# A change to a kernel

A Trainium2 kernel in raw Bass. Each change is traced through the code before it is run; then its result is given, and at the end why.

## The inputs

From the reference program:

~~~python
kernel_name = 'mk_recurrent_d1_jaxref_r8_6560c7'
~~~

The reference program's inputs, by name, type and shape:

~~~text
L0_attn_x: float32 [8, 512, 128]
L0_attn_Wq: float32 [8, 128, 128]
L0_attn_bq: float32 [8, 128]
L0_attn_Wk: float32 [8, 128, 128]
L0_attn_bk: float32 [8, 128]
L0_attn_Wv: float32 [8, 128, 128]
L0_attn_bv: float32 [8, 128]
L0_attn_Wo: float32 [8, 128, 128]
L0_attn_bo: float32 [8, 128]
L0_attn_g1: float32 [8, 128]
L0_attn_be1: float32 [8, 128]
L0_attn_g2: float32 [8, 128]
L0_attn_be2: float32 [8, 128]
L0_attn_W1: float32 [8, 128, 512]
L0_attn_c1: float32 [8, 512]
L0_attn_W2: float32 [8, 512, 128]
L0_attn_c2: float32 [8, 128]
L0_attn_gf: float32 [128]
L0_attn_bef: float32 [128]
L0_ffn_ln_g: float32 [128]
L0_ffn_ln_b: float32 [128]
L0_ffn_bn_g: float32 [128]
L0_ffn_bn_b: float32 [128]
L0_ffn_bn_mean: float32 [128]
L0_ffn_bn_var: float32 [128]
L0_ffn_Wr: float32 [128, 8]
L0_ffn_br: float32 [8]
L0_ffn_W_down: float32 [8, 128, 64]
L0_ffn_b_down: float32 [8, 64]
L0_ffn_W_up: float32 [8, 64, 128]
L0_ffn_b_up: float32 [8, 128]
~~~

## The kernel

This version passes the check below. Parts that the changes do not touch are left out, as marked.

~~~python
import concourse.bass as bass
from concourse import mybir
from contextlib import ExitStack
P = 128
EPS = 1e-5
DEN_EPS = 1e-6
def build(nc, x, Wq, bq, Wk, bk, Wv, bv, Wo, bo, g1, be1, g2, be2, W1, c1, W2, c2, gf, bef,
          ln_g, ln_b, bn_g, bn_b, bn_mean, bn_var, Wr, br, W_down, b_down, W_up, b_up, out):
    F32 = mybir.dt.float32
    F32R = mybir.dt.float32r
    I32 = mybir.dt.int32
    ALU = mybir.AluOpType
    ACT = mybir.ActivationFunctionType
    AX = mybir.AxisListType
    SEQS, S, D = x.shape
    L = Wq.shape[0]
    F = W1.shape[2]
    FC = F // P
    DH = D // 16
    UNITS = L * SEQS
    TT = S // P
# ... lines 22 to 25 left out
    with ExitStack() as ctx:
        def sb(name, shape, dt=F32):
            return ctx.enter_context(nc.sbuf_tensor(name, shape, dt))
# ... lines 29 to 32 left out
        ident = sb("ident", [P, P])
# ... lines 34 to 38 left out
        eps_col = sb("eps_col", [P, 1])
# ... lines 40 to 49 left out
        C_LN_G, C_LN_B, C_BN_G, C_BN_B, C_BN_MEAN, C_BN_VAR, C_GF, C_BEF = range(8)
# ... lines 51 to 54 left out
        z_hi = sb("z_hi", [P, SEQS, S], F32R)
        z_lo = sb("z_lo", [P, SEQS, S], F32R)
# ... lines 57 to 68 left out
        cg2_hi = sb("cg2_hi", [P, D], F32R)
        cg2_lo = sb("cg2_lo", [P, D], F32R)
# ... lines 71 to 86 left out
        c1_f = sb("c1_f", [P, FC])
        colb = sb("colb", [P, FC + 2])
        cb2 = sb("cb2", [P, 1])
# ... lines 90 to 106 left out
        hc2 = sb("hc2", [P, S])
        sq2 = sb("sq2", [P, S])
        sq2_hi = sb("sq2_hi", [P, S], F32R)
        sq2_lo = sb("sq2_lo", [P, S], F32R)
        lnv1 = sb("lnv1", [P, S])
        lnv2 = sb("lnv2", [P, S])
        rstd1 = sb("rstd1", [P, S])
        rstd2 = sb("rstd2", [P, S])
# ... lines 115 to 117 left out
        z2 = sb("z2", [P, S])
        hid = sb("hid", [P, FC, S])
        hid_hi = sb("hid_hi", [P, FC, S], F32R)
        hid_lo = sb("hid_lo", [P, FC, S], F32R)
        kv_ps = [ps(f"kv_ps{i}", [P, TT // 2, 2 * D]) for i in range(2)]
        q_ps = ps("q_ps", [P, S])
        small_ps = ps("small_ps", [P, 512])
        KV_KSUM, KVT, KVO = small_ps[:, 0:P + 1], small_ps[:, 2 * P:3 * P], small_ps[:, 3 * P:4 * P]
        BIAS, COLB = small_ps[:, 0:2 * P], small_ps[:, 2 * P:2 * P + 8]
        att_ps = ps("att_ps", [P, S])
        up_ps = [ps(f"up_ps{i}", [P, S]) for i in range(2)]
        down_ps = ps("down_ps", [P, S])
        names = """const_ready vec_in ffn_vec_in row_in cols_ps cols_ready lv_ready ffn_cols_ps ffn_cols_ready
            bn_stats stats ln_x_s r_x_ready r_x_sq v_xn_ready r_xn_ready r_f_ready
            xn xn_ps xn_hi zf zf_ps zf_fm_s bn_ln bn_rstd bn_chain logit_ps logit softmax_e gate_diag
            gate_ps gate_bc_ready routed expert_in e_down e_hid_s e_up gated
            raw_loaded sp_waited att_fold ffn_fold wqkv_split cg2_split wo_ready w1_split ffnw_split
            attb_ps ffnb_ps attb_ready cb1_ready c1_ready cb2_ready
# ... lines 136 to 142 stand in the diff
        def load_layer(sp, l):
# ... lines 144 to 147 left out
            sp.dma_start(raw_bkv[0:1, 0:D], bk[l:l + 1, :] if isinstance(l, int) else bk[bass.ds(l, 1), :]).then_inc(s["raw_loaded"], 16)
            sp.dma_start(raw_bkv[0:1, D:2 * D], bv[l:l + 1, :] if isinstance(l, int) else bv[bass.ds(l, 1), :]).then_inc(s["raw_loaded"], 16)
# ... lines 150 to 175 left out
        def dve_split_wqkv(dve, l, wait_free):
            dve.wait_ge(s["att_fold"], l * ATT_STEPS + 6)
            if wait_free:
                dve.wait_ge(s["qproj"], l * SEQS)
                dve.wait_ge(s["kvproj"], l * SEQS * 2)
            nc.vector.tensor_copy(wqkv_hi[:, :], fold_att[:, :]).then_inc(s["wqkv_split"], 1)
            dve.wait_ge(s["wqkv_split"], l * 2 + 1)
            nc.vector.tensor_tensor(wqkv_lo[:, :], fold_att[:, :], wqkv_hi[:, :].bitcast(F32),
                                    ALU.subtract).then_inc(s["wqkv_split"], 1)
# ... lines 185 to 214 left out
        def dve_fold_ffn_first(dve, l, wait_free):
# ... lines 216 to 267 left out
        def pe_fold_biases(pe, l, wait_free):
# ... lines 269 to 289 left out
        e_hid = sb("e_hid", [HID + 1, 2, S])
# ... lines 291 to 293 left out
        r_x = sb("r_x", [P, SEQS * TT])
# ... lines 295 to 301 stand in the diff
        bn_v = sb("bn_v", [P, 2])
# ... lines 303 to 308 left out
        CONSTS = 14
# ... lines 310 to 318 stand in the diff
                if b % 2 == 0:
                    dve.wait_ge(x_in[b // 2], 16)
                for t in range(TT):
                    nc.vector.bn_stats(st[:, b * TT + t, :], x_tm[:, b, t, :]).then_inc(s["bn_stats"], 1)
            for i in range(b0 * TT, b1 * TT):
                dve.wait_ge(s["bn_stats"], i + 1)
                nc.vector.bn_aggr(mv[:, i, :], st[:, i, :]).then_inc(s["stats"], 1)
        def dve_stats_of_xn(dve, g):
            i0, i1 = STATS_GROUPS[g][0] * TT, STATS_GROUPS[g][1] * TT
            dve.wait_ge(s["r_x_ready"], g + 1)
            nc.vector.tensor_tensor(v_xn[:, i0:i1], r_x[:, i0:i1], r_x[:, i0:i1], ALU.mult).then_inc(s["r_x_sq"], 1)
            dve.wait_ge(s["r_x_sq"], g + 1)
            nc.vector.tensor_tensor(v_xn[:, i0:i1], v_xn[:, i0:i1], mv[:, i0:i1, 1], ALU.mult).then_inc(s["v_xn_ready"], 1)
        def dve_r_f(dve, g):
            i0, i1 = STATS_GROUPS[g][0] * TT, STATS_GROUPS[g][1] * TT
            dve.wait_ge(s["r_xn_ready"], g + 1)
            nc.vector.tensor_tensor(r_f[:, i0:i1], r_xn[:, i0:i1], r_x[:, i0:i1], ALU.mult).then_inc(s["r_f_ready"], 1)
        def act_rstd_x(act, g):
            i0, i1 = STATS_GROUPS[g][0] * TT, STATS_GROUPS[g][1] * TT
            act.wait_ge(s["stats"], i1)
            nc.scalar.activation(ln_x[:, i0:i1], mv[:, i0:i1, 1], ACT.Ln, bias=eps_col[:, :]).then_inc(s["ln_x_s"], 1)
            act.wait_ge(s["ln_x_s"], 2 * g + 1)
            nc.scalar.activation(r_x[:, i0:i1], ln_x[:, i0:i1], ACT.Exp, scale=-0.5).then_inc(s["r_x_ready"], 1)
            act.wait_ge(s["v_xn_ready"], g + 1)
# ... lines 343 to 348 stand in the diff
            for t in range(TT):
# ... lines 350 to 373 stand in the diff
                i = b * TT + t
                nc.gpsimd.tensor_scalar(zf_tm[:, b % 2, t * D:(t + 1) * D], x_tm[:, b, t, :], mv[:, i, 0:1],
                                        r_f[:, i:i + 1], ALU.subtract, ALU.mult).then_inc(s["zf"], 1)
        def pe_zf_transpose(pe, b):
            pe.wait_ge(s["zf"], TT * (b + 1))
            if b >= 1:
                pe.wait_ge(s["zf_fm_s"], b)
            else:
                pe.wait_ge(s["ffn_cols_ready"], 1)
            for t in range(TT):
                last = nc.tensor.transpose(down_ps[:, t * P:(t + 1) * P], zf_tm[:, b % 2, t * D:(t + 1) * D], ident[:, :])
            last.then_inc(s["zf_ps"], 1)
        def act_zf_fm(act, b):
            act.wait_ge(s["zf_ps"], b + 1)
            nc.scalar.activation(zf_fm[:, b, :], down_ps[:, :], ACT.Identity,
                                 scale=ffn_cols[:, C_LN_G:C_LN_G + 1], bias=ffn_cols[:, C_LN_B:C_LN_B + 1],
                                 accum_out=zf_sum[:, b:b + 1]).then_inc(s["zf_fm_s"], 1)
# ... lines 391 to 464 left out
        def pe_expert_down(pe, b):
            if b == 0:
                pe.wait_ge(s["expert_in"], SEQS * 64)
            if b >= 2:
                pe.wait_ge(s["e_hid_s"], b - 1)
            if b == 1:
                pe.wait_ge(s["cbf_ready"], 1)
            bank = small_ps if b % 2 else q_ps
            nc.tensor.matmul(bank[0:HID, :], ew_down[:, b, :], zf_fm[:, b, :], start=True, stop=True).then_inc(s["e_down"], 1)
        def dve_expert_relu(dve, b):
            dve.wait_ge(s["e_down"], b + 1)
            if b >= 2:
                dve.wait_ge(s["e_up"], b - 1)
            bank = small_ps if b % 2 else q_ps
            nc.vector.tensor_scalar(e_hid[0:HID, b % 2, :], bank[0:HID, :], eb_down[:, b:b + 1], 0.0,
                                    ALU.add, ALU.max).then_inc(s["e_hid_s"], 1)
        def pe_expert_up(pe, b):
            pe.wait_ge(s["e_hid_s"], b + 1)
            if b >= 2:
                pe.wait_ge(s["gated"], b - 1)
            for t in range(TT):
                last = nc.tensor.matmul(kv_ps[b % 2][:, t // 2, (t % 2) * D:(t % 2 + 1) * D],
                                        e_hid[:, b % 2, t * P:(t + 1) * P], ew_up[:, b, :], start=True, stop=True)
            last.then_inc(s["e_up"], 1)
        def act_expert_silu(act, b):
# ... lines 490 to 492 left out
            nc.scalar.activation(gate_tm[:, b, :, :], kv_ps[b % 2][:, :, :], ACT.Silu,
                                 scale=gate_bc[:, b:b + 1]).then_inc(s["gated"], 1)
        def dve_final_fold_1(dve):
            dve.wait_ge(s["cg2_split"], L * 2)
            nc.vector.tensor_scalar(fold_cg2[:, :], centre[:, :], layer_vecs[:, L, V_G2P:V_G2P + 1], None,
                                    ALU.mult).then_inc(s["fin_fold"], 1)
            dve.wait_ge(s["att_done"], UNITS)
            dve.wait_ge(s["fin_fold"], 1)
            nc.vector.tensor_copy(cg2_hi[:, :], fold_cg2[:, :]).then_inc(s["fin_fold"], 1)
            dve.wait_ge(s["fin_fold"], 2)
            nc.vector.tensor_tensor(cg2_lo[:, :], fold_cg2[:, :], cg2_hi[:, :].bitcast(F32),
                                    ALU.subtract).then_inc(s["fin_fold"], 1)
        def pe_final_bias(pe):
            pe.wait_ge(s["kvo_sb"], UNITS)
            nc.tensor.matmul(COLB[:, 0:1], centre[:, :], layer_vecs[:, L, V_BE2P:V_BE2P + 1],
                             start=True, stop=True).then_inc(s["cbf_ps"], 1)
# ... lines 509 to 531 stand in the diff
            if w >= 2:
                pe.wait_ge(s["fin_ln_s"], w - 1)
            nc.tensor.matmul(fin_var_ps[w % 2][:, :], mean_f32[:, :], fin_sq[:, w % 2, :],
                             start=True, stop=True).then_inc(s["fin_var"], 1)
        def act_final_rstd(act, w):
            act.wait_ge(s["fin_var"], w + 1)
            if w >= 1:
# ... lines 539 to 552 stand in the diff
                                    ffn_cols[:, C_BEF:C_BEF + 1], ALU.mult, ALU.add).then_inc(s["fin_y"], 1)
        def pe_final_transpose(pe, w):
            pe.wait_ge(s["fin_y"], w + 1)
            if w >= 2:
                pe.wait_ge(s["fin_gated"], w - 1)
            for t in range(TT):
                last = nc.tensor.transpose(fin_out_ps[w % 2][:, t * P:(t + 1) * P],
                                           fin_zb[:, w % 2, t * P:(t + 1) * P], ident[:, :])
            last.then_inc(s["fin_out_ps"], 1)
        def dve_final_gate(dve, w):
            dve.wait_ge(s["fin_out_ps"], w + 1)
            nc.vector.tensor_tensor(gate_tm[:, w], fin_out_ps[w % 2][:, :].rearrange("p (t d) -> p t d", d=D), gate_tm[:, w],
                                    ALU.mult).then_inc(s["fin_gated"], 1)
# ... lines 566 to 568 left out
        def three_pass(dst, w_hi, w_lo, a_hi, a_lo, start, stop):
            nc.tensor.matmul(dst, w_hi, a_hi, start=start, stop=False)
            nc.tensor.matmul(dst, w_lo, a_hi, start=False, stop=False)
            return nc.tensor.matmul(dst, w_hi, a_lo, start=False, stop=stop)
        def is_unit(u):
            return not isinstance(u, int) or 0 <= u < UNITS
        def after_first(u):
            return not isinstance(u, int) or u > 0
        def p_is_not(p, n):
            return not isinstance(p, int) or p != n
        def is_layer(l):
# ... lines 580 to 586 stand in the diff
                a_hi, a_lo = z_hi[:, b, t * P:(t + 1) * P], z_lo[:, b, t * P:(t + 1) * P]
                dst = kv_ps[half][:, t % 2, :]
                nc.tensor.matmul(dst, a_hi, wqkv_hi[:, D:3 * D], start=True, stop=False)
                nc.tensor.matmul(dst, a_hi, wqkv_lo[:, D:3 * D], start=False, stop=False)
                last = nc.tensor.matmul(dst, a_lo, wqkv_hi[:, D:3 * D], start=False, stop=True)
            last.then_inc(s["kvproj"], 1)
# ... lines 593 to 597 left out
        def pe_kv_ksum(pe, u, half):
# ... lines 599 to 602 left out
            for t in (2 * half, 2 * half + 1):
                last = nc.tensor.matmul(KV_KSUM, k_phi[:, t, :], kv1[:, t, D:2 * D + 1], start=(t == 0), stop=(t == TT - 1))
            if half == 1:
                last.then_inc(s["kv_ps"], 1)
        def pe_kv_transpose(pe, u):
            pe.wait_ge(s["kvblk"], u + 1)
            nc.tensor.transpose(KVT, kv_blk[:, :], ident[:, :]).then_inc(s["kvt_ps"], 1)
        def pe_kvo_den(pe, u):
# ... lines 611 to 613 left out
            if is_unit(u - 1):
# ... lines 615 to 620 stand in the diff
            pe.wait_ge(s["kvo_sb"], u + 1)
            pe.wait_ge(s["qn"], u + 1)
            nc.tensor.matmul(att_ps[:, :], kvo[:, :], q_n[:, :], start=False, stop=True).then_inc(s["att_done"], 1)
        def pe_var2(pe, u):
            if is_unit(u + 1):
                pe.wait_ge(s["gelu"], (u + 2) * FC - 1)
            pe.wait_ge(s["sq2lo_s"], u + 1)
            nc.tensor.matmul(up_ps[0][:, :], mean_mat[:, :], sq2_hi[:, :], start=True, stop=False)
            nc.tensor.matmul(up_ps[0][:, :], mean_mat[:, :], sq2_lo[:, :], start=False, stop=True).then_inc(s["var2"], 1)
# ... lines 630 to 635 left out
        def pe_up(pe, u, b, chunks):
# ... lines 637 to 644 left out
            for j in chunks:
                if j >= 2:
                    pe.wait_ge(s["gelu"], u * FC + j - 1)
                three_pass(up_ps[j % 2][:, :], w1_hi[:, j * P:(j + 1) * P], w1_lo[:, j * P:(j + 1) * P],
                           z1_hi[:, b % 2, :], z1_lo[:, b % 2, :], True, True).then_inc(s["up"], 1)
        def pe_down(pe, u, b):
            if after_first(u):
                pe.wait_ge(s["hc2_s"], u)
            three_pass(down_ps[:, :], cg1_hi[:, :], cg1_lo[:, :], z1_hi[:, b % 2, :], z1_lo[:, b % 2, :], True, False)
            for j in range(FC):
                pe.wait_ge(s["hid_lo_s"], u * FC + j + 1)
# ... lines 656 to 662 stand in the diff
                if b == 2:
                    pe.wait_ge(s["w1_split"], l * 2 + 2)
                pe_up(pe, p - 2, b, (0, 1))
# ... lines 666 to 686 left out
            if att:
# ... lines 688 to 693 stand in the diff
                pe_down(pe, p - 2, b)
            if att:
                if b == 0:
                    pe.wait_ge(s["cg2_split"], l * 2 + 2)
# ... lines 698 to 728 stand in the diff
                    act.wait_ge(s["z1_s"], p - 1)
                nc.scalar.activation(rstd1[:, :], lnv1[:, :], ACT.Exp, scale=-0.5).then_inc(s["rstd1_s"], 1)
            if att:
                act.wait_ge(s["den_ps"], p + 1)
                nc.scalar.activation(den[:, :], up_ps[1][:, :], ACT.Ln, bias=den_eps_col[:, :]).then_inc(s["den_sb"], 1)
# ... lines 734 to 736 left out
                nc.scalar.activation(rden[:, :], den[:, :], ACT.Exp, scale=-1.0).then_inc(s["rden_s"], 1)
            if proj:
                act.wait_ge(s["kmin"], p + 2)
                if after_first(p + 1):
                    act.wait_ge(s["kphi"], p + 1)
                nc.scalar.activation(k_exp[:, :, :], k_min[:, :, :], ACT.Exp, bias=neg1_col[:, :]).then_inc(s["kexp"], 1)
                act.wait_ge(s["qmin"], p + 2)
                if after_first(p + 1):
                    act.wait_ge(s["qphi"], p + 1)
# ... lines 746 to 758 stand in the diff
                    act.wait_ge(s["cb1_ready"], l + 1)
                if after_first(p):
                    act.wait_ge(s["sq1lo_s"], p)
                nc.scalar.activation(sq1[:, :], att_ps[:, :], ACT.Square, bias=cb1[:, :]).then_inc(s["sq1_s"], 1)
        def dve_kv_bias(dve, u):
            if after_first(u):
                dve.wait_ge(s["kv_ps"], u)
# ... lines 766 to 780 left out
        def dve_k_phi(dve, u, between=None):
# ... lines 782 to 795 left out
        def dve_blocks(dve, u):
            dve.wait_ge(s["kv_ps"], u + 1)
            if after_first(u):
                dve.wait_ge(s["den_ps"], u)
# ... lines 800 to 805 stand in the diff
        def dve_kvt(dve, u):
            dve.wait_ge(s["kvt_ps"], u + 1)
            if after_first(u):
                dve.wait_ge(s["kvo_ps"], u)
            nc.vector.tensor_copy(kvT_blk[:, :], KVT).then_inc(s["kvt_sb"], 1)
        def dve_kvo(dve, u):
            dve.wait_ge(s["kvo_ps"], u + 1)
# ... lines 813 to 829 stand in the diff
                    dve.wait_ge(s["var1"], p - 1)
                nc.vector.tensor_copy(sq1_hi[:, :], sq1[:, :]).then_inc(s["sq1hi_s"], 1)
# ... lines 832 to 844 stand in the diff
            if ffn:
                dve_hid_hi(dve, u, (2,))
            if att:
                dve_kvt(dve, p)
            if ffn:
                dve_hid_hi(dve, u, (3,))
# ... lines 851 to 860 stand in the diff
                dve.wait_ge(s["rstd1_s"], p)
                if after_first(p - 1):
                    dve.wait_ge(s["z1lo_s"], p - 1)
# ... lines 864 to 871 stand in the diff
                dve.wait_ge(s["z1_s"], p)
                if is_unit(p - 3):
                    dve.wait_ge(s["down"], p - 2)
                nc.vector.tensor_copy(z1_hi[:, (b - 1) % 2, :], z1[:, :]).then_inc(s["z1hi_s"], 1)
            if att and b == 0 and folded:
# ... lines 877 to 882 stand in the diff
                    dve.wait_ge(s["att_done"], p)
                nc.vector.tensor_tensor(q_n[:, :], q_phi[:, :], rden[:, :], ALU.mult).then_inc(s["qn"], 1)
# ... lines 885 to 887 left out
            elif att:
# ... lines 889 to 892 left out
            if b == SEQS - 3 and fold:
                dve_fold_att_first(dve, l + 1, True)
                dve_fold_ffn_first(dve, l + 1, True)
            if b == SEQS - 2 and fold:
                dve_split_wqkv(dve, l + 1, True)
            if b == SEQS - 1 and fold and att:
# ... lines 899 to 935 stand in the diff
                def load_x(i):
                    sp.dma_start(x_tm[:, 2 * i:2 * i + 2, :, :], x_dram[:, 2 * i:2 * i + 2]).then_inc(x_in[i], 16)
                load_x(0)
                for i, v in enumerate((bq, bo, g1, be1, g2, be2, c2)):
                    sp.dma_start(vec_rows[i * L:(i + 1) * L, :], v).then_inc(s["vec_in"], 16)
# ... lines 941 to 978 left out
            def _(pool):
# ... lines 980 to 996 left out
                nc.gpsimd.tensor_tensor(centre[:, :], ident[:, :], mean_f32[:, :], ALU.subtract).then_inc(c, 1)
# ... lines 998 to 1004 left out
                    pool_period(pool, 0, b)
# ... lines 1006 to 1033 stand in the diff
                        pe_period(pe, l, b)
# ... lines 1035 to 1076 stand in the diff
                        act_period(act, l, b)
# ... lines 1078 to 1090 stand in the diff
                        act_final_rstd(act, k - 1)
            @block.vector
            def _(dve):
                dve_stats(dve, 0)
                dve_stats_of_xn(dve, 0)
                dve_xn(dve, 0)
                dve_r_f(dve, 0)
                dve_cols(dve)
# ... lines 1099 to 1152 stand in the diff
def kernel(**inputs):
    import numpy as np
# ... lines 1155 to 1167 left out
~~~

## The check

Each version is built for the chip and then run in the instruction-level simulator with its race detector on. The run must end, and the outputs must be finite and agree with the reference within bounds. A version can fail by a data race, a semaphore race, a deadlock, NaN or inf, wrong values, a read of memory that it has not written, or a refusal by the build. The simulator fills memory that was never written with NaN and refuses most reads of bytes that still belong to an earlier tile. The race detector takes semaphore waits and drains, with what follows from them, as order. Queue order serves between TensorE's matmuls and transposes, except in the row-tile case below; on another engine it does not order a compute instruction's write after an earlier compute instruction's read, whatever the distance. It also counts as data races, when nothing orders them, two engines on one PSUM bank and 32-partition quadrant, reads included; two matmuls from different row tiles of one tiling mode into one bank and quadrant; and two Pool instructions in which different Q7 cores both read or both write the same 16 partitions, the cores being counted from each operand's start partition. A wait on an engine's compute instruction covers its earlier compute instructions. Most reads of SBUF or PSUM bytes last written under another tensor's name are refused, padding included.

## Change 1, to the kernel above

~~~diff
--- before.py
+++ after.py
@@ -136,7 +136,7 @@
             kvproj qproj kv_biased kmin kexp kexpm1 kphi qmin qexp qexpm1 qphi
             kv_ps ksumblk kvblk kvt_ps kvt_sb kvo_ps kvo_sb den_ps den_sb rden_s qn att_done
             sq1_s sq1hi_s sq1lo_s var1 lnv1_s rstd1_s z1_s z1hi_s z1lo_s
-            up gelu hid_hi_s hid_lo_s down hc2_s sq2_s sq2hi_s sq2lo_s var2 lnv2_s rstd2_s z2_s z2hi_s state
+            up gelu hid_hi_s hid_lo_s down hc2_s sq2_s sq2hi_s sq2lo_s var2 lnv2_s rstd2_s z2_s z2hi_s state x_state
             fin_fold cbf_ps cbf_ready fin_h fin_sq_s fin_var fin_ln_s fin_rstd_s fin_z fin_y fin_out_ps
             fin_gated y_ready out_sent""".split()
         s = {n: sem(n) for n in names}
@@ -295,7 +295,8 @@
         v_xn = sb("v_xn", [P, SEQS * TT])
         r_xn = sb("r_xn", [P, SEQS * TT])
         r_f = sb("r_f", [P, SEQS * TT])
-        xn_tm = hid[:, 2:4, :]
+        fin_zb = sb("fin_zb", [P, 2, S])
+        xn_tm = fin_zb[:, :, :]
         zf_tm = hid[:, 0:2, :]
         zf_fm = gate_tm[:, :, :, :].rearrange("p b s d -> p b (s d)")
         zf_sum = sb("zf_sum", [P, SEQS])
@@ -310,9 +311,8 @@
         cbf = sb("cbf", [P, 1])
         fin_sq = sb("fin_sq", [P, 2, S])
         fin_ln = sb("fin_ln", [P, S])
-        fin_rstd = sb("fin_rstd", [P, S])
-        fin_zb = sb("fin_zb", [P, 2, S])
-        STATS_GROUPS = ((0, 2), (2, SEQS))
+        fin_rstd = sb("fin_rstd", [P, 2, S])
+        STATS_GROUPS = [(i, i + 2) for i in range(0, SEQS, 2)]
         def dve_stats(dve, g):
             b0, b1 = STATS_GROUPS[g]
             for b in range(b0, b1):
@@ -343,6 +343,7 @@
             nc.scalar.activation(ln_x[:, i0:i1], v_xn[:, i0:i1], ACT.Ln, bias=eps_col[:, :]).then_inc(s["ln_x_s"], 1)
             act.wait_ge(s["ln_x_s"], 2 * g + 2)
             nc.scalar.activation(r_xn[:, i0:i1], ln_x[:, i0:i1], ACT.Exp, scale=-0.5).then_inc(s["r_xn_ready"], 1)
+        LATE_XN = range(4, SEQS)
         def dve_xn(dve, b):
             if b >= 2:
                 dve.wait_ge(s["xn_ps"], b - 1)
@@ -350,24 +351,27 @@
                 i = b * TT + t
                 nc.vector.tensor_scalar(xn_tm[:, b % 2, t * D:(t + 1) * D], x_tm[:, b, t, :], mv[:, i, 0:1],
                                         r_x[:, i:i + 1], ALU.subtract, ALU.mult).then_inc(s["xn"], 1)
+        def xn_bank(b):
+            return att_ps if b in LATE_XN else up_ps[0]
         def pe_xn_transpose(pe, b):
             pe.wait_ge(s["xn"], TT * (b + 1))
-            if b >= 1:
-                pe.wait_ge(s["state"], b)
+            if b in LATE_XN:
+                pe.wait_ge(s["z1_s"], b - 3)
+            elif b >= 1:
+                pe.wait_ge(s["x_state"], b)
             for t in range(TT):
-                last = nc.tensor.transpose(up_ps[0][:, t * P:(t + 1) * P], xn_tm[:, b % 2, t * D:(t + 1) * D], ident[:, :])
+                last = nc.tensor.transpose(xn_bank(b)[:, t * P:(t + 1) * P], xn_tm[:, b % 2, t * D:(t + 1) * D], ident[:, :])
             last.then_inc(s["xn_ps"], 1)
         def act_xn_hi(act, b):
             act.wait_ge(s["xn_ps"], b + 1)
-            nc.scalar.activation(z_hi[:, b, :], up_ps[0][:, :], ACT.Identity).then_inc(s["xn_hi"], 1)
+            nc.scalar.activation(z_hi[:, b, :], xn_bank(b)[:, :], ACT.Identity).then_inc(s["xn_hi"], 1)
         def dve_xn_lo(dve, b):
             dve.wait_ge(s["xn_hi"], b + 1)
-            nc.vector.tensor_tensor(z_lo[:, b, :], up_ps[0][:, :], z_hi[:, b, :].bitcast(F32),
-                                    ALU.subtract).then_inc(s["state"], 1)
+            nc.vector.tensor_tensor(z_lo[:, b, :], xn_bank(b)[:, :], z_hi[:, b, :].bitcast(F32),
+                                    ALU.subtract).then_inc(s["x_state"], 1)
         def pool_zf(pool, b):
-            for g in range(2):
-                if b == STATS_GROUPS[g][0]:
-                    pool.wait_ge(s["r_f_ready"], g + 1)
+            if b % 2 == 0:
+                pool.wait_ge(s["r_f_ready"], b // 2 + 1)
             if b >= 2:
                 pool.wait_ge(s["zf_ps"], b - 1)
             for t in range(TT):
@@ -509,23 +513,25 @@
         def dve_final_bias(dve):
             dve.wait_ge(s["cbf_ps"], 1)
             nc.vector.tensor_copy(cbf[:, :], COLB[:, 0:1]).then_inc(s["cbf_ready"], 1)
-        fin_h_ps = kv_ps
+        fin_h_ps = (kv_ps[0][:, :, :].rearrange("p a b -> p (a b)"), kv_ps[1][:, :, :].rearrange("p a b -> p (a b)"), down_ps[:, :])
         fin_var_ps = (q_ps, small_ps)
         fin_out_ps = (att_ps, up_ps[1])
         def pe_final_centre(pe, w):
-            pe.wait_ge(s["state"], UNITS + w + 1)
+            pe.wait_ge(s["state"], UNITS - SEQS + w + 1)
             if w == 0:
                 pe.wait_ge(s["fin_fold"], 3)
                 pe.wait_ge(s["gated"], SEQS)
-            if w >= 2:
-                pe.wait_ge(s["fin_z"], w - 1)
-            three_pass(fin_h_ps[w % 2][:, :, :], cg2_hi[:, :], cg2_lo[:, :], z_hi[:, w, :], z_lo[:, w, :],
+            if w == 2:
+                pe.wait_ge(s["hc2_s"], UNITS)
+            if w >= 3:
+                pe.wait_ge(s["fin_z"], w - 2)
+            three_pass(fin_h_ps[w % 3], cg2_hi[:, :], cg2_lo[:, :], z_hi[:, w, :], z_lo[:, w, :],
                        True, True).then_inc(s["fin_h"], 1)
         def act_final_square(act, w):
             act.wait_ge(s["fin_h"], w + 1)
             if w >= 2:
                 act.wait_ge(s["fin_var"], w - 1)
-            nc.scalar.activation(fin_sq[:, w % 2, :], fin_h_ps[w % 2][:, :, :], ACT.Square,
+            nc.scalar.activation(fin_sq[:, w % 2, :], fin_h_ps[w % 3], ACT.Square,
                                  bias=cbf[:, :]).then_inc(s["fin_sq_s"], 1)
         def pe_final_var(pe, w):
             pe.wait_ge(s["fin_sq_s"], w + 1)
@@ -539,14 +545,14 @@
                 act.wait_ge(s["fin_rstd_s"], w)
             nc.scalar.activation(fin_ln[:, :], fin_var_ps[w % 2][:, :], ACT.Ln, bias=eps_col[:, :]).then_inc(s["fin_ln_s"], 1)
             act.wait_ge(s["fin_ln_s"], w + 1)
-            if w >= 1:
-                act.wait_ge(s["fin_z"], w)
-            nc.scalar.activation(fin_rstd[:, :], fin_ln[:, :], ACT.Exp, scale=-0.5).then_inc(s["fin_rstd_s"], 1)
+            if w >= 2:
+                act.wait_ge(s["fin_z"], w - 1)
+            nc.scalar.activation(fin_rstd[:, w % 2, :], fin_ln[:, :], ACT.Exp, scale=-0.5).then_inc(s["fin_rstd_s"], 1)
         def dve_final_z(dve, w):
             dve.wait_ge(s["fin_rstd_s"], w + 1)
             if w >= 2:
                 dve.wait_ge(s["fin_out_ps"], w - 1)
-            nc.vector.scalar_tensor_tensor(fin_zb[:, w % 2, :], fin_h_ps[w % 2][:, :, :].rearrange("p a b -> p (a b)"), cbf[:, :], fin_rstd[:, :],
+            nc.vector.scalar_tensor_tensor(fin_zb[:, w % 2, :], fin_h_ps[w % 3], cbf[:, :], fin_rstd[:, w % 2, :],
                                            ALU.add, ALU.mult).then_inc(s["fin_z"], 1)
             dve.wait_ge(s["fin_z"], w + 1)
             nc.vector.tensor_scalar(fin_zb[:, w % 2, :], fin_zb[:, w % 2, :], ffn_cols[:, C_GF:C_GF + 1],
@@ -580,7 +586,10 @@
             return not isinstance(l, int) or l < L
         def pe_kv(pe, u, b, half):
             if half == 0:
-                pe.wait_ge(s["state"], u + 1)
+                if isinstance(u, int) and u < SEQS:
+                    pe.wait_ge(s["x_state"], u + 1)
+                else:
+                    pe.wait_ge(s["state"], u - SEQS + 1)
                 if after_first(u):
                     pe.wait_ge(s["kv_biased"], u * 2)
             for t in (2 * half, 2 * half + 1):
@@ -615,6 +624,8 @@
                 pe.wait_ge(s["lnv1_s"], u)
             nc.tensor.matmul(up_ps[1][:, :], ksum_blk[:, :], q_phi[:, :], start=True, stop=True).then_inc(s["den_ps"], 1)
         def pe_att(pe, u, b):
+            if isinstance(u, int) and u + 3 in LATE_XN:
+                pe.wait_ge(s["x_state"], u + 4)
             if after_first(u):
                 pe.wait_ge(s["z1_s"], u)
             three_pass(att_ps[:, :], cg2_hi[:, :], cg2_lo[:, :], z_hi[:, b, :], z_lo[:, b, :], True, False)
@@ -656,7 +667,7 @@
                 last = three_pass(down_ps[:, :], w2_hi[:, j, :], w2_lo[:, j, :], hid_hi[:, j, :], hid_lo[:, j, :],
                                   False, j == FC - 1)
             last.then_inc(s["down"], 1)
-        def pe_period(pe, l, b):
+        def pe_period(pe, l, b, between=None):
             p = l * SEQS + b
             att, ffn, ln1, ln2, proj = is_unit(p), is_unit(p - 2), is_unit(p - 1), is_unit(p - 3), is_unit(p + 1)
             if ffn:
@@ -688,6 +699,8 @@
                 if b == 0:
                     pe.wait_ge(s["wo_ready"], l + 1)
                 pe_kvo_den(pe, p)
+            if between:
+                between()
             if ffn:
                 if b == 2:
                     pe.wait_ge(s["ffnw_split"], l * 4 + 4)
@@ -698,31 +711,42 @@
                 pe_att(pe, p, b)
             if b == SEQS - 2 and is_layer(l + 1):
                 pe_fold_biases(pe, l + 1, True)
-        def act_period(act, l, b):
+        def act_gelu(act, u, chunks):
+            for j in chunks:
+                act.wait_ge(s["up"], u * FC + j + 1)
+                if after_first(u):
+                    act.wait_ge(s["hid_lo_s"], (u - 1) * FC + j + 1)
+                nc.scalar.activation(hid[:, j, :], up_ps[j % 2][:, :], ACT.Gelu,
+                                     bias=c1_f[:, j:j + 1]).then_inc(s["gelu"], 1)
+        def act_ln_var2(act, v):
+            act.wait_ge(s["var2"], v + 1)
+            nc.scalar.activation(lnv2[:, :], up_ps[0][:, :], ACT.Ln, bias=eps_col[:, :]).then_inc(s["lnv2_s"], 1)
+        def act_rstd2(act, v):
+            act.wait_ge(s["lnv2_s"], v + 1)
+            if after_first(v):
+                act.wait_ge(s["z2_s"], v)
+            nc.scalar.activation(rstd2[:, :], lnv2[:, :], ACT.Exp, scale=-0.5).then_inc(s["rstd2_s"], 1)
+        def act_hc2(act, u):
+            act.wait_ge(s["down"], u + 1)
+            if after_first(u):
+                act.wait_ge(s["z2_s"], u)
+            nc.scalar.activation(hc2[:, :], down_ps[:, :], ACT.Identity, bias=cb2[:, :]).then_inc(s["hc2_s"], 1)
+        def act_period(act, l, b, between=None):
             p = l * SEQS + b
             att, ffn, ln1, ln2, proj = is_unit(p), is_unit(p - 2), is_unit(p - 1), is_unit(p - 3), is_unit(p + 1)
             u, v = p - 2, p - 3
             if ffn:
                 if b == 2:
                     act.wait_ge(s["c1_ready"], l + 1)
-                for j in range(FC):
-                    act.wait_ge(s["up"], u * FC + j + 1)
-                    if after_first(u):
-                        act.wait_ge(s["hid_lo_s"], (u - 1) * FC + j + 1)
-                    nc.scalar.activation(hid[:, j, :], up_ps[j % 2][:, :], ACT.Gelu,
-                                         bias=c1_f[:, j:j + 1]).then_inc(s["gelu"], 1)
+                act_gelu(act, u, range(FC))
                 nc.scalar.preload_act_table_set("natural_log_exp_and_others")
             if ln2:
-                act.wait_ge(s["var2"], v + 1)
-                nc.scalar.activation(lnv2[:, :], up_ps[0][:, :], ACT.Ln, bias=eps_col[:, :]).then_inc(s["lnv2_s"], 1)
+                act_ln_var2(act, v)
             if ln1:
                 act.wait_ge(s["var1"], p)
                 nc.scalar.activation(lnv1[:, :], up_ps[1][:, :], ACT.Ln, bias=eps_col[:, :]).then_inc(s["lnv1_s"], 1)
             if ln2:
-                act.wait_ge(s["lnv2_s"], v + 1)
-                if after_first(v):
-                    act.wait_ge(s["z2_s"], v)
-                nc.scalar.activation(rstd2[:, :], lnv2[:, :], ACT.Exp, scale=-0.5).then_inc(s["rstd2_s"], 1)
+                act_rstd2(act, v)
             if ln1:
                 act.wait_ge(s["lnv1_s"], p)
                 if after_first(p - 1):
@@ -746,13 +770,12 @@
                 nc.scalar.activation(q_exp[:, :], q_min[:, :], ACT.Exp).then_inc(s["qexp"], 1)
             if att and is_unit(p - 1) and p_is_not(p, 1):
                 nc.scalar.preload_act_table_set("gelu_and_others")
+            if between:
+                between()
             if ffn:
-                act.wait_ge(s["down"], u + 1)
                 if b == 2:
                     act.wait_ge(s["cb2_ready"], l + 1)
-                if after_first(u):
-                    act.wait_ge(s["z2_s"], u)
-                nc.scalar.activation(hc2[:, :], down_ps[:, :], ACT.Identity, bias=cb2[:, :]).then_inc(s["hc2_s"], 1)
+                act_hc2(act, u)
             if att:
                 act.wait_ge(s["att_done"], p + 1)
                 if b == 0:
@@ -800,6 +823,8 @@
             nc.vector.tensor_scalar(ksum_blk[:, :], head_mask[:, :], KV_KSUM[:, D:D + 1], None, ALU.mult).then_inc(s["ksumblk"], 1)
             nc.vector.tensor_tensor(kv_blk[:, :], KV_KSUM[:, 0:D], head_mask[:, :], ALU.mult).then_inc(s["kvblk"], 1)
         def dve_hid_hi(dve, u, chunks):
+            if after_first(u):
+                dve.wait_ge(s["down"], u)
             for j in chunks:
                 dve.wait_ge(s["gelu"], u * FC + j + 1)
                 nc.vector.tensor_copy(hid_hi[:, j, :], hid[:, j, :]).then_inc(s["hid_hi_s"], 1)
@@ -813,17 +838,27 @@
             if after_first(u):
                 dve.wait_ge(s["att_done"], u)
             nc.vector.tensor_copy(kvo[:, :], KVO).then_inc(s["kvo_sb"], 1)
-        def dve_period(dve, l, b):
+        def dve_sq2_hi(dve, v):
+            dve.wait_ge(s["sq2_s"], v + 1)
+            if after_first(v):
+                dve.wait_ge(s["var2"], v)
+            nc.vector.tensor_copy(sq2_hi[:, :], sq2[:, :]).then_inc(s["sq2hi_s"], 1)
+        def dve_z2(dve, v):
+            dve.wait_ge(s["rstd2_s"], v + 1)
+            if after_first(v):
+                dve.wait_ge(s["state"], v)
+            nc.vector.tensor_tensor(z2[:, :], hc2[:, :], rstd2[:, :], ALU.mult).then_inc(s["z2_s"], 1)
+        def dve_z2_hi(dve, v, b):
+            dve.wait_ge(s["z2_s"], v + 1)
+            nc.vector.tensor_copy(z_hi[:, b, :], z2[:, :]).then_inc(s["z2hi_s"], 1)
+        def dve_period(dve, l, b, early=None, between=None):
             p = l * SEQS + b
             att, ffn, ln1, ln2, proj = is_unit(p), is_unit(p - 2), is_unit(p - 1), is_unit(p - 3), is_unit(p + 1)
             u, v = p - 2, p - 3
             fold = is_layer(l + 1)
             folded = not isinstance(l, int) or 0 < l < L
             if ln2:
-                dve.wait_ge(s["sq2_s"], v + 1)
-                if after_first(v):
-                    dve.wait_ge(s["var2"], v)
-                nc.vector.tensor_copy(sq2_hi[:, :], sq2[:, :]).then_inc(s["sq2hi_s"], 1)
+                dve_sq2_hi(dve, v)
             if ln1:
                 dve.wait_ge(s["sq1_s"], p)
                 if after_first(p - 1):
@@ -832,13 +867,13 @@
                 dve.wait_ge(s["sq1hi_s"], p)
                 nc.vector.tensor_tensor(sq1_lo[:, :], sq1[:, :], sq1_hi[:, :].bitcast(F32),
                                         ALU.subtract).then_inc(s["sq1lo_s"], 1)
+            if early:
+                early()
             if b == 0 and folded:
                 dve_split_cg2(dve, l, True)
             if b == 2 and folded:
                 dve_split_ffn(dve, l, True)
             if ffn:
-                if after_first(u):
-                    dve.wait_ge(s["down"], u)
                 dve_hid_hi(dve, u, (0, 1))
             if att:
                 dve_blocks(dve, p)
@@ -851,10 +886,7 @@
             if proj:
                 dve_kv_bias(dve, p + 1)
             if ln2:
-                dve.wait_ge(s["rstd2_s"], v + 1)
-                if after_first(v):
-                    dve.wait_ge(s["state"], v + SEQS)
-                nc.vector.tensor_tensor(z2[:, :], hc2[:, :], rstd2[:, :], ALU.mult).then_inc(s["z2_s"], 1)
+                dve_z2(dve, v)
             if proj:
                 dve_k_min(dve, p + 1)
             if ln1:
@@ -864,8 +896,7 @@
                 nc.vector.scalar_tensor_tensor(z1[:, :], att_ps[:, :], cb1[:, :], rstd1[:, :],
                                                ALU.add, ALU.mult).then_inc(s["z1_s"], 1)
             if ln2:
-                dve.wait_ge(s["z2_s"], v + 1)
-                nc.vector.tensor_copy(z_hi[:, (b - 3) % SEQS, :], z2[:, :]).then_inc(s["z2hi_s"], 1)
+                dve_z2_hi(dve, v, (b - 3) % SEQS)
             if proj:
                 dve_q_min(dve, p + 1)
             if ln1:
@@ -877,6 +908,8 @@
                 nc.vector.tensor_copy(cb1[:, :], colb[:, 0:1]).then_inc(s["cb1_ready"], 1)
             if b == 2 and folded:
                 dve_fold_cb2(dve, l, True)
+            if between:
+                between()
             if att:
                 dve.wait_ge(s["rden_s"], p + 1)
                 if after_first(p):
@@ -899,37 +932,45 @@
                 dve_fold_wo(dve, l + 1, True)
             if b == SEQS - 2 and fold:
                 dve_fold_att_biases(dve, l + 1, True)
+        def pool_sq2_lo(pool, v):
+            pool.wait_ge(s["sq2hi_s"], v + 1)
+            if after_first(v):
+                pool.wait_ge(s["var2"], v)
+            nc.gpsimd.tensor_tensor(sq2_lo[:, :], sq2[:, :], sq2_hi[:, :].bitcast(F32),
+                                    ALU.subtract).then_inc(s["sq2lo_s"], 1)
+        def pool_hid_lo(pool, u):
+            if after_first(u):
+                pool.wait_ge(s["down"], u)
+            for j in range(FC):
+                pool.wait_ge(s["hid_hi_s"], u * FC + j + 1)
+                nc.gpsimd.tensor_tensor(hid_lo[:, j, :], hid[:, j, :], hid_hi[:, j, :].bitcast(F32),
+                                        ALU.subtract).then_inc(s["hid_lo_s"], 1)
+        def pool_z2_lo(pool, v, b):
+            pool.wait_ge(s["z2hi_s"], v + 1)
+            nc.gpsimd.tensor_tensor(z_lo[:, b, :], z2[:, :], z_hi[:, b, :].bitcast(F32),
+                                    ALU.subtract).then_inc(s["state"], 1)
+        def pool_sq2(pool, u):
+            pool.wait_ge(s["hc2_s"], u + 1)
+            if after_first(u):
+                pool.wait_ge(s["sq2lo_s"], u)
+            nc.gpsimd.tensor_tensor(sq2[:, :], hc2[:, :], hc2[:, :], ALU.mult).then_inc(s["sq2_s"], 1)
         def pool_period(pool, l, b):
             p = l * SEQS + b
             ffn, ln1, ln2 = is_unit(p - 2), is_unit(p - 1), is_unit(p - 3)
             u, v = p - 2, p - 3
             if ln2:
-                pool.wait_ge(s["sq2hi_s"], v + 1)
-                if after_first(v):
-                    pool.wait_ge(s["var2"], v)
-                nc.gpsimd.tensor_tensor(sq2_lo[:, :], sq2[:, :], sq2_hi[:, :].bitcast(F32),
-                                        ALU.subtract).then_inc(s["sq2lo_s"], 1)
+                pool_sq2_lo(pool, v)
             if ffn:
-                if after_first(u):
-                    pool.wait_ge(s["down"], u)
-                for j in range(FC):
-                    pool.wait_ge(s["hid_hi_s"], u * FC + j + 1)
-                    nc.gpsimd.tensor_tensor(hid_lo[:, j, :], hid[:, j, :], hid_hi[:, j, :].bitcast(F32),
-                                            ALU.subtract).then_inc(s["hid_lo_s"], 1)
+                pool_hid_lo(pool, u)
             if ln1:
                 pool.wait_ge(s["z1hi_s"], p)
                 nc.gpsimd.tensor_tensor(z1_lo[:, (b - 1) % 2, :], z1[:, :], z1_hi[:, (b - 1) % 2, :].bitcast(F32),
                                         ALU.subtract).then_inc(s["z1lo_s"], 1)
             if ln2:
-                pool.wait_ge(s["z2hi_s"], v + 1)
-                nc.gpsimd.tensor_tensor(z_lo[:, (b - 3) % SEQS, :], z2[:, :], z_hi[:, (b - 3) % SEQS, :].bitcast(F32),
-                                        ALU.subtract).then_inc(s["state"], 1)
+                pool_z2_lo(pool, v, (b - 3) % SEQS)
             if ffn:
-                pool.wait_ge(s["hc2_s"], u + 1)
-                if after_first(u):
-                    pool.wait_ge(s["sq2lo_s"], u)
-                nc.gpsimd.tensor_tensor(sq2[:, :], hc2[:, :], hc2[:, :], ALU.mult).then_inc(s["sq2_s"], 1)
-        LAST_STEP_BEFORE = 3
+                pool_sq2(pool, u)
+        LAST_STEP_BEFORE = 2
         with nc.Block() as block:
             @block.sync
             def _(sp):
@@ -1006,28 +1047,37 @@
                 with pool.Fori(1, L - 1) as l:
                     for b in range(SEQS):
                         pool_period(pool, l, b)
-                for b in range(SEQS + 3):
+                for b in range(SEQS + 1):
                     pool_period(pool, L - 1 + b // SEQS, b % SEQS)
+                pool_hid_lo(pool, UNITS - 1)
+                pool_sq2_lo(pool, UNITS - 2)
+                pool_z2_lo(pool, UNITS - 2, SEQS - 2)
+                pool_sq2(pool, UNITS - 1)
+                pool_sq2_lo(pool, UNITS - 1)
+                pool_z2_lo(pool, UNITS - 1, SEQS - 1)
                 for w in range(SEQS):
                     pool_final_residual(pool, w)
             @block.tensor
             def _(pe):
                 pe_cols(pe)
                 pe_xn_transpose(pe, 0)
+                pe_fold_biases(pe, 0, False)
                 pe_period(pe, -1, SEQS - 1)
-                pe_fold_biases(pe, 0, False)
                 pe_xn_transpose(pe, 1)
                 pe_period(pe, 0, 0)
                 pe_ffn_cols(pe)
-                for b in range(2, SEQS):
-                    pe_zf_transpose(pe, b - 2)
-                    pe_xn_transpose(pe, b)
-                pe_zf_transpose(pe, SEQS - 2)
-                pe_zf_transpose(pe, SEQS - 1)
-                pe_period(pe, 0, 1)
+                pe_xn_transpose(pe, 2)
+                pe_xn_transpose(pe, 3)
+                for b in range(4):
+                    pe_zf_transpose(pe, b)
+                pe_period(pe, 0, 1, lambda: pe_xn_transpose(pe, 4))
+                for b in range(4, SEQS):
+                    pe_zf_transpose(pe, b)
                 pe_logits(pe)
                 pe_gate_bc(pe)
-                for b in range(2, SEQS):
+                for b in range(2, 5):
+                    pe_period(pe, 0, b, lambda: pe_xn_transpose(pe, b + 3))
+                for b in range(5, SEQS):
                     pe_period(pe, 0, b)
                 with pe.Fori(1, L - 1) as l:
                     for b in range(SEQS):
@@ -1035,42 +1085,55 @@
                 for b in range(SEQS):
                     pe_period(pe, L - 1, b)
                 pe_period(pe, L, 0)
+                last = UNITS - 1
                 pe_final_bias(pe)
                 pe_expert_down(pe, 0)
-                for b in range(1, SEQS):
-                    pe_expert_down(pe, b)
-                    pe_expert_up(pe, b - 1)
-                pe_expert_up(pe, SEQS - 1)
-                pe_period(pe, L, 1)
-                for k in range(SEQS + 2):
+                pe_expert_down(pe, 1)
+                pe_expert_up(pe, 0)
+                pe_up(pe, last, 1, range(FC))
+                pe_expert_down(pe, 2)
+                pe_expert_up(pe, 1)
+                pe_expert_down(pe, 3)
+                pe_down(pe, last, 1)
+                for b in range(2, SEQS):
+                    pe_expert_up(pe, b)
+                    if b + 2 < SEQS:
+                        pe_expert_down(pe, b + 2)
+                pe_var2(pe, last - 1)
+                for k in range(SEQS + 3):
                     if k == LAST_STEP_BEFORE:
-                        pe_period(pe, L, 2)
+                        pe_var2(pe, last)
                     if k < SEQS:
                         pe_final_centre(pe, k)
                     if 0 <= k - 1 < SEQS:
                         pe_final_var(pe, k - 1)
-                    if k >= 2:
-                        pe_final_transpose(pe, k - 2)
+                    if k >= 3:
+                        pe_final_transpose(pe, k - 3)
             @block.scalar
             def _(act):
                 nc.scalar.preload_act_table_set("natural_log_exp_and_others")
                 act.wait_ge(s["const_ready"], CONSTS)
                 act_rstd_x(act, 0)
                 act_xn_hi(act, 0)
+                act_rstd_x(act, 1)
                 act_period(act, -1, SEQS - 1)
                 act_xn_hi(act, 1)
                 act_period(act, 0, 0)
+                act_rstd_x(act, 2)
+                act_rstd_x(act, 3)
                 act_bn_rstd(act)
-                act_rstd_x(act, 1)
-                for b in range(2, SEQS):
-                    act_zf_fm(act, b - 2)
-                    act_xn_hi(act, b)
-                act_zf_fm(act, SEQS - 2)
-                act_zf_fm(act, SEQS - 1)
-                act_period(act, 0, 1)
+                act_xn_hi(act, 2)
+                act_xn_hi(act, 3)
+                for b in range(4):
+                    act_zf_fm(act, b)
+                act_period(act, 0, 1, lambda: act_xn_hi(act, 4))
+                for b in range(4, SEQS):
+                    act_zf_fm(act, b)
                 act_softmax(act)
                 nc.scalar.preload_act_table_set("gelu_and_others")
-                for b in range(2, SEQS):
+                for b in range(2, 5):
+                    act_period(act, 0, b, lambda: act_xn_hi(act, b + 3))
+                for b in range(5, SEQS):
                     act_period(act, 0, b)
                 with act.Fori(1, L - 1) as l:
                     for b in range(SEQS):
@@ -1078,13 +1141,19 @@
                 for b in range(SEQS):
                     act_period(act, L - 1, b)
                 act_period(act, L, 0)
+                last = UNITS - 1
+                nc.scalar.preload_act_table_set("gelu_and_others")
+                act_gelu(act, last, range(FC))
                 for b in range(SEQS):
                     act_expert_silu(act, b)
-                nc.scalar.preload_act_table_set("gelu_and_others")
-                act_period(act, L, 1)
+                nc.scalar.preload_act_table_set("natural_log_exp_and_others")
+                act_ln_var2(act, last - 1)
+                act_rstd2(act, last - 1)
+                act_hc2(act, last)
                 for k in range(SEQS + 1):
                     if k == LAST_STEP_BEFORE:
-                        act_period(act, L, 2)
+                        act_ln_var2(act, last)
+                        act_rstd2(act, last)
                     if k < SEQS:
                         act_final_square(act, k)
                     if k >= 1:
@@ -1099,54 +1168,69 @@
                 dve_xn(dve, 1)
                 dve.wait_ge(s["const_ready"], CONSTS)
                 dve_fold_att_first(dve, 0, False)
+                dve_fold_ffn_first(dve, 0, False)
+                dve_split_wqkv(dve, 0, False)
                 dve_xn_lo(dve, 0)
-                dve_split_wqkv(dve, 0, False)
-                dve_fold_ffn_first(dve, 0, False)
+                dve_stats(dve, 1)
+                dve_stats_of_xn(dve, 1)
                 dve_fold_att_biases(dve, 0, False)
+                dve_r_f(dve, 1)
                 dve.wait_ge(s["attb_ready"], 5)
                 dve_period(dve, -1, SEQS - 1)
                 dve_xn_lo(dve, 1)
                 dve_fold_wo(dve, 0, False)
                 dve_split_cg2(dve, 0, False)
                 nc.vector.tensor_copy(cb1[:, :], colb[:, 0:1]).then_inc(s["cb1_ready"], 1)
-                dve_period(dve, 0, 0)
+                dve_period(dve, 0, 0, None, lambda: dve_stats(dve, 2))
+                dve_stats_of_xn(dve, 2)
+                dve_xn(dve, 2)
+                dve_r_f(dve, 2)
                 dve.wait_ge(s["ffn_cols_ps"], 1)
                 nc.vector.tensor_copy(ffn_cols[:, :], down_ps[:, 0:8]).then_inc(s["ffn_cols_ready"], 1)
-                dve_stats(dve, 1)
-                dve_stats_of_xn(dve, 1)
-                dve_xn(dve, 2)
-                dve_r_f(dve, 1)
-                for b in range(3, SEQS):
-                    dve_xn(dve, b)
-                    dve_xn_lo(dve, b - 1)
-                dve_xn_lo(dve, SEQS - 1)
-                dve_period(dve, 0, 1)
+                dve_xn(dve, 3)
+                dve_stats(dve, 3)
+                dve_stats_of_xn(dve, 3)
+                dve_xn_lo(dve, 2)
+                dve_r_f(dve, 3)
+                dve_xn_lo(dve, 3)
+                dve_period(dve, 0, 1, lambda: dve_xn(dve, 4))
+                dve_xn_lo(dve, 4)
                 dve_batch_norm(dve)
                 dve_route(dve)
                 dve_split_w1(dve, 0, False)
                 dve_split_ffn(dve, 0, False)
                 dve_fold_c1(dve, 0, False)
                 dve_fold_cb2(dve, 0, False)
-                for b in range(2, SEQS):
+                for b in range(2, 5):
+                    dve_period(dve, 0, b, lambda: dve_xn(dve, b + 3))
+                    dve_xn_lo(dve, b + 3)
+                for b in range(5, SEQS):
                     dve_period(dve, 0, b)
                 with dve.Fori(1, L - 1) as l:
                     for b in range(SEQS):
                         dve_period(dve, l, b)
                 for b in range(SEQS):
                     dve_period(dve, L - 1, b)
-                dve_final_fold_1(dve)
-                dve_period(dve, L, 0)
+                dve_period(dve, L, 0, lambda: dve_final_fold_1(dve))
+                last = UNITS - 1
                 dve_final_bias(dve)
-                for b in range(SEQS):
+                dve_expert_relu(dve, 0)
+                dve_expert_relu(dve, 1)
+                dve_hid_hi(dve, last, range(FC))
+                dve_sq2_hi(dve, last - 1)
+                for b in range(2, SEQS):
                     dve_expert_relu(dve, b)
-                dve_period(dve, L, 1)
-                for k in range(SEQS + 2):
+                dve_z2(dve, last - 1)
+                dve_z2_hi(dve, last - 1, SEQS - 2)
+                for k in range(1, SEQS + 3):
                     if k == LAST_STEP_BEFORE:
-                        dve_period(dve, L, 2)
-                    if 0 <= k - 1 < SEQS:
-                        dve_final_z(dve, k - 1)
-                    if k >= 2:
-                        dve_final_gate(dve, k - 2)
+                        dve_sq2_hi(dve, last)
+                        dve_z2(dve, last)
+                        dve_z2_hi(dve, last, SEQS - 1)
+                    if 0 <= k - 2 < SEQS:
+                        dve_final_z(dve, k - 2)
+                    if k >= 3:
+                        dve_final_gate(dve, k - 3)
 NAMES = ("x", "Wq", "bq", "Wk", "bk", "Wv", "bv", "Wo", "bo", "g1", "be1", "g2", "be2", "W1", "c1", "W2", "c2",
          "gf", "bef")
 FFN_NAMES = ("ln_g", "ln_b", "bn_g", "bn_b", "bn_mean", "bn_var", "Wr", "br", "W_down", "b_down", "W_up", "b_up")
~~~

### Trace

1. The hunks in order (S = 512, D = 128, TT = 4, FC = 4; SEQS taken as 8):
   - Names: adds semaphore `x_state`.
   - `fin_zb` is allocated earlier and `xn_tm` becomes a view of it.
   - `fin_rstd` becomes `[P, 2, S]`, 2 KiB more per partition. `STATS_GROUPS` becomes four pairs.
   - The xn path: b in 4..7 uses `att_ps`, the rest `up_ps[0]`. `dve_xn_lo` increments `x_state`. `pool_zf` waits `r_f_ready` per pair.
   - The final stage: three `fin_h_ps` banks (kv_ps[0], kv_ps[1], down_ps) and `fin_rstd` slot w % 2.
   - `pe_kv`, `pe_att` and `dve_z2`: new counts on `state` and `x_state`.
   - Periods: helpers are split out, with `early` and `between` callbacks. `dve_hid_hi` takes over the `down` wait.
   - The preludes and tails of PE, ACT and DVE are reordered, and Pool's tail. `LAST_STEP_BEFORE` is 2.

2. `state` counts. Only `pool_z2_lo` now increments `state`, so after unit v it is v+1. `pe_kv` for u = 8 waits 8-8+1 = 1, which is unit 0, the writer of z slot 0. `dve_z2(v)` waits `state` >= v. `pe_final_centre(w)` waits UNITS-8+w+1, which is last-layer unit w. `x_state` has one incrementer, DVE. Both counts are monotonic from one engine, so there is no semaphore race.

3. Stats groups. ACT order is rstd_x(0), (1), period (0,0), (2), (3). DVE runs stats(1) before period (-1,7), stats(2) inside period (0,0), stats(3) after `dve_xn(3)`. Could ACT and DVE lock? `act_rstd_x(3)` waits `stats` 32. DVE reaches stats(3) after `ffn_cols_ps`. If `act_bn_rstd`, now behind rstd_x(3), fed `pe_ffn_cols`, that would be a cycle. The bodies are left out. The column C_BN_VAR is in `ffn_cols`, which DVE copies from `down_ps`, so the printed data flow makes bn_rstd a consumer of `ffn_cols`, not a producer. No cycle is shown.

4. `ln_x`: the second Ln of a group follows `v_xn_ready`, which follows `r_x_ready`, so the earlier Exp read is complete. The counts 2g+1 and 2g+2 hold since the groups run in order.

5. Early xn in `up_ps[0]`. Transpose 1 waits `x_state` 1, 2 waits 2, 3 waits 3, each the previous `dve_xn_lo`. `dve_xn(3)` waits `xn_ps` 2, so slot 1 is free. `pe_up(0)` later writes `up_ps[0]`. Is it after `dve_xn_lo(3)`? Transpose 4 waits `xn` 20; `dve_xn(4)` is after `dve_xn_lo(3)` on DVE, and a wait covers earlier instructions. Closed.

6. Late xn in `att_ps`, period (0,1). DVE `early` runs `dve_xn(4)`, waiting `xn_ps` 3. PE's transpose 4 waits `z1_s` 1: unit 0 has been read out by Square (z1 depends on it through rstd1) and by z1. Then ACT `between` copies to z_hi, and `dve_xn_lo(4)` follows `dve_period(0,1)`. `pe_att(1)` waits `x_state` 5. Does `dve_period(0,1)` need something behind `pe_att(1)`? Its last printed waits are `rden_s` 2 and `att_done` 1; ACT makes rden before `between`. No cycle. The kv projection is in lines left out before `between`, since the printed remainder after it holds only `pe_down`, `pe_att` and `pe_fold_biases`.

7. Period (0,2): transpose 5 waits `z1_s` 2. `z1(1)` waits `z1lo_s` 1 from Pool. Whether Pool must first finish the eight `pool_zf` calls is in lines left out; even so, zf transposes 4..7 precede period (0,2) on PE, so that ends. `pe_down(0)` sits after `between` and before `pe_att(2)`, which waits `x_state` 6; hid_hi(0) and its gelu precede it in DVE and ACT. Period (0,4): transpose 7, `z1_s` 4, `pe_att(4)` waits 8. Period (0,5) has none. `pe_kv` for u = 4 in period (0,3) waits 5, u = 7 in (0,6) waits 8, all already produced. The lambdas read `b` while the loop variable is current, so late binding does no harm.

8. zf moves: transposes 0..3 before period (0,1), 4..7 after, same order on ACT. `down_ps` is guarded by `zf_fm_s` b. `hid[:, 0:2]` is overwritten by gelu of unit 0, whose `up` follows all zf transposes on PE. `xn_tm` in `fin_zb` is last read before the final stage.

9. `pe_fold_biases(0)` now precedes period (-1,7). DVE does both first folds and the wqkv split before `dve_xn_lo(0)`, and `dve_fold_att_biases` afterwards. PE transpose 0 is earlier, so ACT's xn_hi(0) is not blocked. The body's waits are left out; nothing printed closes a loop.

10. Tail, last = UNITS-1. PE: down(0), down(1), up(0), `pe_up(last)`, down(2), up(1), down(3), `pe_down(last)`. DVE does relu 0, 1 first, satisfying `e_hid_s` 2 for up(1) and down(3), then hid_hi(last). Pool runs hid_lo(last), so `pe_down` ends before relu 2 is needed. up(2) waits `gated` 1; ACT has finished gelu(last) by then. relu(3) waits `e_up` 2. The loop runs to up(7). `pe_up` receives `range(FC)`; its opening waits are left out.

11. `pe_var2(last-1)` waits `gelu` (last+1)*4-1 and `sq2lo_s` last. Pool issues that after hid_lo, DVE's sq2_hi after hid_hi. ACT: ln_var2, rstd2, hc2(last) waiting `z2_s` last, given by `dve_z2(last-1)`. Pool then does sq2(last). `pe_var2(last)` rewrites `up_ps[0]`: sq2lo(last) follows hc2(last), after lnv2(last-1) on ACT. Closed. The `lnv2` rewrite follows the same chain.

12. Final pipeline. PE k=0: centre(0); k=1: centre(1), var(0); k=2: var2(last), centre(2), var(1). ACT k=1: square(1), rstd(0); k=2: lnv2(last). DVE k=2: sq2_hi(last), z2, z2_hi, z(0). var2(last) needs only Pool and that DVE sq2_hi. centre(2) into `down_ps` waits `hc2_s` UNITS. centre(3) waits `fin_z` 1; slot 0's square preceded var(0) and z(0). A middle k=5: centre(5) waits `fin_z` 3 from z(2), DVE k=4; z(2) needs `fin_out_ps` 1, transpose(0) at PE k=3. No cycle. The last k=10: transpose(7), gate(7), with z(7) at k=9.

13. `fin_rstd` slot w % 2 waits `fin_z` w-1, the read of w-2. `fin_ln` keeps the `fin_rstd_s` w wait. Each `fin_h_ps` view is 512 fp32, one bank, on TensorE write and ACT/DVE read; the Trainium skill's PSUM page limits one matmul to one bank, and raises a collision for two engines in one bank and quadrant, which the waits above exclude.

14. `dve_final_fold_1` as `early` waits `att_done` UNITS, met by PE period (L-1,7), before cg2_hi is overwritten. `dve_hid_hi` repeating `down` >= u names a unit PE has already issued in the previous period.

15. Activation sets: natural_log is preloaded before lnv2(last-1); any preload inside silu is left out. Finite values are expected as the maths is unchanged.

16. No fault is met. The riskiest access is the transpose of xn 4..7 into `att_ps` between live attention units; `pe.wait_ge(s["z1_s"], b - 3)` and `pe.wait_ge(s["x_state"], u + 4)` close it on both sides. What remains are the hidden waits in `pe_up`, `pe_fold_biases` and `act_bn_rstd`. The forecast is a pass.

Verdict before the run: it passes the check (chance of passing: 80 in 100).

### Result

The version passed the check.

## Why change 1 passed

A near version failed with a data race:

~~~text
RaceCondition: Single-core race (core 0)
WRITE(hid) without proper synchronization with prior op WRITE(hid) which is DVE instruction #198, but this WRITE is only synchronized with DVE instructions through #194.
Prior Instruction I-5106 : DVE TensorScalarPtr wait:S[xn_ps]>=4 out=[dt.float32@hid_set+1536:[[2048, 128], [1, 128]]] in=[dt.float32@x_tm_set+2560:[[4096, 128], [1, 128]], dt.float32@mv_set+40:[[64, 128], [1, 1]], dt.float32@r_x_set+20:[[32, 128], [1, 1]]] op0=AluOpType.subtract reverse0=False op1=AluOpType.mult reverse1=False apply_transpose=False is_tensor_scalar_addr=False is_scalar_tensor_tensor=False is_tensor_tensor_scan=False negate_second_output=False  update:S[xn]++1
[cut]
~~~

From that version to this one:

~~~diff
--- before.py
+++ after.py
@@ -296,5 +296,6 @@
         r_xn = sb("r_xn", [P, SEQS * TT])
         r_f = sb("r_f", [P, SEQS * TT])
-        xn_tm = hid[:, 2:4, :]
+        fin_zb = sb("fin_zb", [P, 2, S])
+        xn_tm = fin_zb[:, :, :]
         zf_tm = hid[:, 0:2, :]
         zf_fm = gate_tm[:, :, :, :].rearrange("p b s d -> p b (s d)")
@@ -312,5 +313,4 @@
         fin_ln = sb("fin_ln", [P, S])
         fin_rstd = sb("fin_rstd", [P, 2, S])
-        fin_zb = sb("fin_zb", [P, 2, S])
         STATS_GROUPS = [(i, i + 2) for i in range(0, SEQS, 2)]
         def dve_stats(dve, g):
~~~

The easiest place to break is the scratch for the late xn tiles. `dve_period(dve, 0, b, lambda: dve_xn(dve, b + 3))` now writes `xn_tm` for b = 5, 6 and 7 inside periods (0,2) to (0,4), while `act_gelu` fills `hid[:, j, :]`. For unit 0 the gelu waits for `up` and `c1_ready`, but not for `hid_lo_s` or a late xn.

The line that keeps it right is `xn_tm = fin_zb[:, :, :]`. The near version had `xn_tm = hid[:, 2:4, :]`. Its message shows I-5106, waiting `xn_ps` >= 4, writing `hid_set+1536` from `x_tm_set+2560`. As 2560 = 5 × 512 and 1536 = 3 × 512, this is `dve_xn(5)` writing chunk 3. The later write, ordered only through DVE #194 against #198, is likely the gelu of unit 0, chunk 3. The rule, from the check and the message, is that two engines' writes to the same bytes need an ordering wait.

The kernel before the change kept `xn_tm` in `hid` safely: PE issued every xn transpose before `pe_period(pe, 0, 1)`, ahead of the first `pe_up`. `fin_zb` has no other user until `dve_final_z`; within xn, `dve.wait_ge(s["xn_ps"], b - 1)` frees each slot.

On a chip. No chip run of this version is shown, and a pass in the simulator leaves that open.

The trace in hindsight. Step 8 comes nearest to the cause: it places the last read of `xn_tm` in `fin_zb` before the final stage, but tests only `hid[:, 0:2]` against gelu. It never asks what chunks 2 and 3 would have met, so the real danger is missed. Step 16 names the `att_ps` transposes as the riskiest access; their guards hold, but the near version failed elsewhere. Steps 3, 7, 9 and 10 leaned on bodies left out (`act_bn_rstd`, the start of Pool's program, `pe_fold_biases`, the opening of `pe_up`); the pass settles those doubts for the simulator.

To carry over. When a prologue step is moved into a steady-state period, check each scratch view it writes against the buffer's owner in that period, including first-unit paths that skip their reuse wait.
